# A change to a kernel

A Trainium2 kernel in raw Bass. Each change is traced through the code before it is run; then its result is given, and at the end why.

## The inputs

The reference program's inputs, by name, type and shape:

~~~text
x: float32 [64, 64, 128]
ctx_1024: float32 [64, 64, 128]
mask_SxS2_bk0: bool [64, 64]
L0_xattn_Wq: float32 [128, 128]
L0_xattn_Wk: float32 [128, 128]
L0_xattn_Wv: float32 [128, 128]
L0_xattn_Wo: float32 [128, 128]
L0_ffn_ln_g: float32 [128]
L0_ffn_ln_b: float32 [128]
L0_ffn_Wr: float32 [128, 7]
L0_ffn_W1: float32 [7, 128, 512]
L0_ffn_W3: float32 [7, 128, 512]
L0_ffn_W2: float32 [7, 512, 128]
L0_ffn_W1s: float32 [128, 512]
L0_ffn_W3s: float32 [128, 512]
L0_ffn_W2s: float32 [512, 128]
~~~

## The kernel

This version passes the check below. Parts that the changes do not touch are left out, as marked.

~~~python
from contextlib import ExitStack
import concourse.bass as bass
from concourse import mybir
F32 = mybir.dt.float32
F16 = mybir.dt.float16
BF16 = mybir.dt.bfloat16
I32 = mybir.dt.int32
U32 = mybir.dt.uint32
U8 = mybir.dt.uint8
ALU = mybir.AluOpType
ACT = mybir.ActivationFunctionType
X = mybir.AxisListType.X
P = 128
EPS = 1e-5
CAPACITY_TOKENS = 4 * 256
TOP_K = 2
BANKS = 8
BANK = 512
def at_least(engine, semaphore, value):
    if isinstance(value, int) and value <= 0:
        return
    engine.wait_ge(semaphore, value)
# ... lines 23 to 25 left out
    def then(self, instruction):
        self.count += 1
        instruction.then_inc(self.semaphore, 1)
        self.engine.wait_ge(self.semaphore, self.count)
def xattn_moe(nc, x, ctx, mask, wq, wk, wv, wo, ln_g, ln_b, wr, w1, w3, w2, w1s, w3s, w2s, normed, out):
    B, S, D = x.shape
    T = B * S
    NT = T // P
    H = 16
    HD = D // H
    SCALE = float(HD) ** -0.5
    E, _, F = w1.shape
    FB = F // P
    CAP = -(-5 * CAPACITY_TOKENS * TOP_K // (4 * E))
    EB = -(-CAP // P)
    NB = E * EB
    G = P // 32
    J = H // G
    HH = H // 2
    CH = 4
    NC = NT // CH
# ... lines 47 to 51 left out
    with ExitStack() as stack:
        def sb(name, shape, dtype=F32):
            return stack.enter_context(nc.sbuf_tensor(name, shape, dtype))
        def sem(name):
            return stack.enter_context(nc.semaphore(name))
        bank = [stack.enter_context(nc.psum_tensor(f"bank{i}", [P, BANK], F32)) for i in range(BANKS)]
        w_raw = sb("w_raw", [P, 4, P])
        w_t = sb("w_t", [P, 4, P])
        wr_sb = sb("wr_sb", [P, E])
        w1_sb = sb("w1_sb", [P, E + 1, F])
        w3_sb = sb("w3_sb", [P, E + 1, F])
        w2_sb = sb("w2_sb", [P, E + 1, FB, D])
        g_col = sb("g_col", [P, 1])
        b_col = sb("b_col", [P, 1])
        ident = sb("ident", [P, P])
# ... lines 67 to 73 left out
        p_index = sb("p_index", [P, 1], I32)
        p_head = sb("p_head", [P, 1], I32)
        p_head_f = sb("p_head_f", [P, 1])
        x_sb = sb("x_sb", [P, NT, D])
# ... lines 78 to 81 left out
        moments = sb("moments", [P, NT, 2])
        rstd = sb("rstd", [P, NT])
        shift = sb("shift", [P, NT])
# ... lines 85 to 94 left out
        probs = sb("probs", [P, 2, 2, HH * S])
        probs_t = sb("probs_t", [P, 2, HH // 2, P])
        att_sum = sb("att_sum", [P, H])
        att_inv = sb("att_inv", [P, H])
# ... lines 99 to 105 stand in the diff
        by_index = sb("by_index", [P, E])
        e_index = sb("e_index", [P, E])
        top = sb("top", [P, TOP_K, NT])
        eq = sb("eq", [P, NT, E])
        rest = sb("rest", [P, NT, E])
        pick = sb("pick", [P, NT])
        one_hot = sb("one_hot", [P, CT, E])
        one_hot_b = sb("one_hot_b", [P, CT, E], BF16)
        upto = sb("upto", [P, P], BF16)
        ones_b = sb("ones_b", [P, P], BF16)
        zeros = sb("zeros", [P, CT])
        totals = sb("totals", [P, CT, E])
        running = sb("running", [P, CT, E])
        place = sb("place", [P, CT, E])
# ... lines 120 to 126 stand in the diff
        blk_b = sb("blk_b", [P, CT], BF16)
# ... lines 128 to 134 stand in the diff
        lane = sb("lane", [P, P], BF16)
        blocks = sb("blocks", [P, NB], BF16)
        at_lane = sb("at_lane", [P, 2, LC, P], BF16)
        at_block = sb("at_block", [P, LC, NB], BF16)
        carried = sb("carried", [P, 2, LC, VALS, NB], BF16)
        table = sb("table", [P, VALS, NB])
        used = sb("used", [P, NB])
        token = sb("token", [P, NB])
        spare = sb("spare", [P, NB])
        slot_gate = sb("slot_gate", [P, NB])
        from_row = sb("from_row", [P, NB], I32)
        to_row = sb("to_row", [P, NB], I32)
        p_index_f = sb("p_index_f", [P, 1])
        tile_index = sb("tile_index", [P, NT], I32)
        iota_i = sb("iota_i", [P, P], I32)
        zero_rows = sb("zero_rows", [P, D])
        xe = sb("xe", [P, NB, D])
        xe_t = sb("xe_t", [P, 2, EB, P])
        silu = sb("silu", [P, 2, CH * P])
        gated = sb("gated", [P, 2, FB, CH * P])
        ye = sb("ye", [P, 2, EB, D])
# ... lines 156 to 159 left out
        experts_loaded = sem("experts_loaded")
        ctx_loaded = [sem("ctx_loaded0"), sem("ctx_loaded1")]
        pool_consts = sem("pool_consts")
        pool_step = sem("pool_step")
        dve_step = sem("dve_step")
# ... lines 165 to 169 left out
        xc_ready = sem("xc_ready")
        qk_projected = sem("qk_projected")
        qk_high = sem("qk_high")
        qk_low = sem("qk_low")
# ... lines 174 to 179 stand in the diff
        max_ready = sem("max_ready")
        shift_ready = sem("shift_ready")
        exp_ready = sem("exp_ready")
        p_transposed = sem("p_transposed")
# ... lines 184 to 191 left out
        stats_ready = sem("stats_ready")
        x1_kept = sem("x1_kept")
        t_ready = sem("t_ready")
# ... lines 195 to 201 stand in the diff
        gate_exp = sem("gate_exp")
        onehot_ready = sem("onehot_ready")
        counted = sem("counted")
        carried_ready = sem("carried_ready")
        tabled = sem("tabled")
        table_ready = sem("table_ready")
        gathered = [sem(f"gathered{e}") for e in range(E)]
        up_done = sem("up_done")
        silu_ready = sem("silu_ready")
        gated_ready = sem("gated_ready")
        down_done = sem("down_done")
        summed = sem("summed")
        zero_ready = sem("zero_ready")
# ... lines 215 to 224 stand in the diff
                    before[i]()
                step(i, i % 2)
            with engine.Fori(LOOP_FROM // 2, LOOP_TO // 2, 1) as pair:
# ... lines 228 to 233 stand in the diff
        @block.sync
        def _(sp):
            q = NT // 4
            for n, w in enumerate((wq, wk, wv, wo)):
                sp.dma_start(w_raw[:, n, :], w).then_inc(w_loaded, 16)
            sp.dma_start(x_sb[:, 0:q, :], x_tiles[:, 0:q, :]).then_inc(x_loaded[0], 16)
            for n in range(2):
                sp.dma_start(ctx_sb[:, n, :], ctx_rows[n * P:(n + 1) * P, :]).then_inc(ctx_loaded[n], 16)
                sp.dma_start(mask_u8[n * S:(n + 1) * S, :], mask).then_inc(small_loaded, 16)
            for n in range(1, 4):
                sp.dma_start(x_sb[:, n * q:(n + 1) * q, :], x_tiles[:, n * q:(n + 1) * q, :]).then_inc(x_loaded[1], 16)
            sp.dma_start(g_col[:, :], ln_g.rearrange("(p a) -> p a", a=1)).then_inc(small_loaded, 16)
            sp.dma_start(b_col[:, :], ln_b.rearrange("(p a) -> p a", a=1)).then_inc(small_loaded, 16)
            sp.dma_start(wr_sb[:, :], wr).then_inc(small_loaded, 16)
            sp.dma_start(w1_sb[:, E, :], w1s).then_inc(shared_loaded, 16)
            sp.dma_start(w3_sb[:, E, :], w3s).then_inc(shared_loaded, 16)
            sp.dma_start(w2_sb[:, E, :, :], w2s.rearrange("(f p) d -> p f d", p=P)).then_inc(shared_loaded, 16)
            with sp.Fori(1, NT // 2, 1) as pair:
                for par in range(2):
# ... lines 253 to 262 stand in the diff
                    sp.wait_ge(t_ready, n + (par + 1))
                    sp.dma_start(normed_tiles[:, bass.ds((n + par) * CH, CH), :], t_sb[:, par, :, :])\
                      .then_inc(t_stored[par], 16)
            sp.wait_ge(zero_ready, 1)
            sp.dma_start(out[T:T + P, :], zero_rows[:, :]).then_inc(out_stored, 16)
            with sp.Fori(0, NC, 1) as c:
                sp.wait_ge(summed, c + 1)
                sp.dma_start(out_tiles[:, bass.ds(c * CH, CH), :], x_sb[:, bass.ds(c * CH, CH), :]).then_inc(out_stored, 16)
            sp.wait_ge(scattered, 16 * EB * E)
        @block.gpsimd
        def _(pool):
            def const(ins):
                ins.then_inc(pool_step, 1)
# ... lines 276 to 282 left out
            pool.affine_select(out=ident[:, :], in_=ident[:, :], compare_op=ALU.not_equal, fill=1.0, base=0,
                               pattern=[[-1, P]], channel_multiplier=1).then_inc(pool_consts, 1)
# ... lines 285 to 296 left out
            pool.affine_select(out=upto[:, :], in_=upto[:, :], compare_op=ALU.is_ge, fill=0.0, base=0,
                               pattern=[[1, P]], channel_multiplier=-1).then_inc(pool_consts, 1)
            pool.iota(j_index[:], pattern=[[1, J], [0, P]], base=0, channel_multiplier=0).then_inc(pool_consts, 1)
            pool.iota(p_index[:, :], pattern=[[0, 1]], base=0, channel_multiplier=1).then_inc(pool_consts, 1)
            pool.iota(iota_i[:, :], pattern=[[1, P]], base=0, channel_multiplier=0).then_inc(pool_consts, 1)
            pool.iota(tile_index[:, :], pattern=[[1, NT]], base=1, channel_multiplier=0).then_inc(pool_consts, 1)
            pool.memset(ones_b[:, :], 1.0).then_inc(pool_consts, 1)
            pool.memset(zeros[:, :], 0.0).then_inc(pool_consts, 1)
            pool.memset(zero_rows[:, :], 0.0).then_inc(zero_ready, 1)
            def keep_tile(n, par):
                at_least(pool, stats_ready, n + 1)
                pool.tensor_copy(x_sb[:, bass.ds(n, 1), :].rearrange("p a d -> p (a d)"), x1_now[:, par, :])
                pool.tensor_copy(stats_all[:, bass.ds(n, 1), :].rearrange("p a d -> p (a d)"), stats_now[:, par, :])\
                    .then_inc(x1_kept, 1)
            with pool.Fori(0, NT // 2, 1) as pair:
                keep_tile(pair * 2, 0)
                keep_tile(pair * 2 + 1, 1)
            pool.wait_ge(table_ready, 1)
            for par in range(2):
                pool.wait_ge(t_stored[par], 16 * (NC // 2))
            for e in range(E):
                for k in range(EB):
                    s = e * EB + k
                    pool.indirect_dma_start(xe[:, s, :], None, normed,
                                            bass.IndirectOffsetOnAxis(ap=from_row[:, s:s + 1].bitcast(U32), axis=0))\
                        .then_inc(gathered[e], 16)
# ... lines 323 to 331 stand in the diff
        @block.tensor
        def _(pe):
            pe.wait_ge(pool_consts, 1)
            pe.wait_ge(w_loaded, 64)
            for n in range(4):
                ins = pe.transpose(bank[0][:, n * P:(n + 1) * P], w_raw[:, n, :], ident[:, :])
            ins.then_inc(w_transposed, 1)
            pe.wait_ge(pool_consts, POOL_CONSTS)
            pe.wait_ge(mask_ready, 1)
            pe.wait_ge(w_ready, 1)
            def transpose_inputs(n, par):
                at_least(pe, qk_low, n)
                pe.wait_ge(ctx_loaded[par], (n // 2 + 1) * 16 if isinstance(n, int) else (n - par) * 8 + 16)
                at_least(pe, xn_ready, n + 1)
                pe.transpose(bank[2][:, 0:P], xn[:, par, :], ident[:, :])
                pe.transpose(bank[2][:, P:2 * P], ctx_sb[:, par, :], ident[:, :]).then_inc(xc_transposed, 1)
# ... lines 348 to 352 left out
            def project_v(n, par):
                at_least(pe, v_placed, n * 2)
                for b in range(2):
                    for half in range(2):
                        ins = pe.matmul(bank[3][half * S:(half + 1) * S, b * P:(b + 1) * P],
# ... lines 358 to 382 left out
            def weigh_values(n, par, half):
# ... lines 384 to 387 left out
                W = 2 * (HD + 1)
                for c in range(HH // 2):
                    pair = half * (HH // 2) + c
                    for b in range(2):
                        ins = pe.matmul(bank[6][b * S:(b + 1) * S, pair * W:(pair + 1) * W],
# ... lines 393 to 405 left out
            def step(i, par):
# ... lines 407 to 423 left out
                    project_out(i - 2)
                if live(i - 1):
                    weigh_values(i - 1, 1 - par, 1)
# ... lines 427 to 506 stand in the diff
                for k in range(EB):
                    ins = pe.transpose(bank[7][:, k * P:(k + 1) * P], xe[:, e * EB + k, :], ident[:, :])
                ins.then_inc(xe_transposed, 1)
# ... lines 510 to 526 stand in the diff
            act.activation(w_t[:, :, :], bank[0][:, :].rearrange("p (n m) -> p n m", n=4), ACT.Copy).then_inc(w_ready, 1)
            def normalise(n, par):
                if isinstance(n, int) and n in (0, NT // 4):
                    act.wait_ge(x_scaled, 1 + n // (NT // 4))
                at_least(act, xc_transposed, n - 1)
                act.activation(xn[:, par, :], x_sb[:, bass.ds(n, 1), :].rearrange("p a d -> p (a d)"), ACT.Identity,
                               scale=rstd[:, bass.ds(n, 1)], bias=shift[:, bass.ds(n, 1)]).then_inc(xn_ready, 1)
# ... lines 534 to 550 left out
            def spread_q_high(n, par):
                at_least(act, scored, n * 2 - 2)
                at_least(act, qk_high, n + 1)
                for g in range(G):
                    rows = slice(g * 32, (g + 1) * 32)
                    ins = act.activation(q_masked[rows, par, 0, g, :], qk_parts[rows, 0, 0, :], ACT.Copy)
                ins.then_inc(q_high_spread, 1)
            def exponentials(n, par, half):
                at_least(act, shift_ready, n * 2 + (half + 1))
                act.activation(probs[:, par, half, :], shifted[:, half, :, :].rearrange("p h k -> p (h k)"), ACT.Exp,
                               scale=SCALE).then_inc(exp_ready, 1)
            def place_values(n, par):
                at_least(act, v_projected, n + 1)
                for half in range(2):
                    rows = slice(half * S, (half + 1) * S)
                    ins = act.activation(
                        v_block[rows, par, :, :, half, 0:HD].rearrange("p b h d -> p (b h) d"),
                        bank[3][rows, 0:2 * P].rearrange("p (h a d) -> p h a d", a=2, d=HD)[:, :, half, :], ACT.Copy)
                    ins.then_inc(v_placed, 1)
            def step(i, par):
# ... lines 571 to 584 left out
                if live(i - 1):
                    copy_probs(i - 1, 1)
                if live(i + 3):
# ... lines 588 to 615 stand in the diff
            then = chain.then
            def inverse_root(out_, v, scratch):
                then(dve.tensor_scalar(out_.bitcast(I32), v.bitcast(I32), 1, None, ALU.logical_shift_right))
                then(dve.tensor_scalar(out_.bitcast(I32), out_.bitcast(I32), -1.0, float(0x5f3759df), ALU.mult, ALU.add))
                for _ in range(3):
                    then(dve.tensor_tensor(scratch, out_, out_, ALU.mult))
                    then(dve.tensor_tensor(scratch, scratch, v, ALU.mult))
                    then(dve.tensor_scalar(scratch, scratch, -0.5, 1.5, ALU.mult, ALU.add))
                    then(dve.tensor_tensor(out_, out_, scratch, ALU.mult))
# ... lines 625 to 628 left out
            dve.wait_ge(pool_consts, POOL_CONSTS)
# ... lines 630 to 635 left out
            def moments_of(tiles):
                even, odd = stats_all[:, tiles, 1], stats_all[:, tiles, 4]
                mean, var, scratch = moments[:, tiles, 0], moments[:, tiles, 1], newton[:, tiles]
                then(dve.tensor_tensor(var, stats_all[:, tiles, 2], stats_all[:, tiles, 5], ALU.add))
                then(dve.tensor_tensor(scratch, even, odd, ALU.subtract))
                then(dve.tensor_tensor(scratch, scratch, scratch, ALU.mult))
                then(dve.scalar_tensor_tensor(out=var, in0=scratch, scalar=D / 4.0, in1=var, op0=ALU.mult, op1=ALU.add))
                then(dve.tensor_scalar(var, var, 1.0 / D, None, ALU.mult))
                then(dve.tensor_tensor(scratch, even, odd, ALU.add))
                then(dve.tensor_scalar(mean, scratch, 0.5, None, ALU.mult))
            def scale_and_shift(tiles, factor, constant):
                then(dve.tensor_scalar(variance[:, tiles], moments[:, tiles, 1], factor, constant, ALU.mult, ALU.add))
                inverse_root(rstd[:, tiles], variance[:, tiles], newton[:, tiles])
                return dve.scalar_tensor_tensor(out=shift[:, tiles], in0=moments[:, tiles, 0], scalar=-1.0,
                                                in1=rstd[:, tiles], op0=ALU.mult, op1=ALU.mult)
            def scale_inputs(first, last, loads):
                dve.wait_ge(x_loaded[loads], 16 * (loads * 2 + 1))
                for n in range(first, last):
                    ins = dve.bn_stats(stats_all[:, n, :], x_sb[:, n, :])
                then(ins)
                tiles = slice(first, last)
                moments_of(tiles)
                scale_and_shift(tiles, 1.0, EPS).then_inc(x_scaled, 1)
# ... lines 659 to 698 left out
            def add_residual(n, par):
                at_least(dve, att_projected, n + 1)
                at_least(dve, x1_kept, n - 1)
                dve.tensor_tensor(x1_now[:, par, :], x_sb[:, bass.ds(n, 1), :].rearrange("p a d -> p (a d)"),
                                  bank[7][:, P:2 * P], ALU.add).then_inc(x1_ready, 1)
# ... lines 704 to 706 left out
            def step(i, par):
# ... lines 708 to 723 left out
                if live(i - 3):
                    take_stats(i - 3, 1 - par)
                if live(i):
# ... lines 727 to 772 stand in the diff
                    source = rest
# ... lines 774 to 838 stand in the diff
                then(dve.tensor_scalar(used[:, :], table[:, 0, :], 0.5, None, ALU.is_gt))
                then(dve.scalar_tensor_tensor(out=token[:, :], in0=table[:, 0, :], scalar=float(P), in1=table[:, 1, :],
                                              op0=ALU.mult, op1=ALU.add))
                then(dve.tensor_scalar(token[:, :], token[:, :], -float(P), 0.0, ALU.add, ALU.max))
                then(dve.tensor_copy(from_row[:, :], token[:, :]))
                then(dve.tensor_scalar(spare[:, :], p_index_f[:, 0:1].to_broadcast([P, NB]), float(T), None, ALU.add))
                then(dve.tensor_tensor(token[:, :], token[:, :], spare[:, :], ALU.subtract))
                then(dve.tensor_tensor(token[:, :], token[:, :], used[:, :], ALU.mult))
# ... lines 847 to 904 stand in the diff
    import numpy as np
    import concourse.bacc as bacc
    from concourse.bass_utils import run_bass_kernel_spmd
    given = [x, ctx_1024, mask_SxS2_bk0, L0_xattn_Wq, L0_xattn_Wk, L0_xattn_Wv, L0_xattn_Wo, L0_ffn_ln_g, L0_ffn_ln_b,
             L0_ffn_Wr, L0_ffn_W1, L0_ffn_W3, L0_ffn_W2, L0_ffn_W1s, L0_ffn_W3s, L0_ffn_W2s]
    names = ["x", "ctx", "mask", "wq", "wk", "wv", "wo", "ln_g", "ln_b", "wr", "w1", "w3", "w2", "w1s", "w3s", "w2s"]
# ... lines 911 to 916 left out
    B, S, D = x.shape
# ... lines 918 to 922 left out
~~~

## The check

Each version is built for the chip and then run in the instruction-level simulator with its race detector on. The run must end, and the outputs must be finite and agree with the reference within bounds. A version can fail by a data race, a semaphore race, a deadlock, NaN or inf, wrong values, a read of memory that it has not written, or a refusal by the build. The simulator fills memory that was never written with NaN and refuses most reads of bytes that still belong to an earlier tile. The race detector takes semaphore waits and drains, with what follows from them, as order. Queue order serves between TensorE's matmuls and transposes, except in the row-tile case below; on another engine it does not order a compute instruction's write after an earlier compute instruction's read, whatever the distance. It also counts as data races, when nothing orders them, two engines on one PSUM bank and 32-partition quadrant, reads included; two matmuls from different row tiles of one tiling mode into one bank and quadrant; and two Pool instructions in which different Q7 cores both read or both write the same 16 partitions, the cores being counted from each operand's start partition. A wait on an engine's compute instruction covers its earlier compute instructions. Most reads of SBUF or PSUM bytes last written under another tensor's name are refused, padding included.

## Change 1, to the kernel above

~~~diff
--- before.py
+++ after.py
@@ -99,7 +99,6 @@
         att = sb("att", [P, H, HD])
         att_t = sb("att_t", [P, P])
         t_sb = sb("t_sb", [P, 2, CH, D])
-        h_now = sb("h_now", [P, 2, CH * P])
         h_t = sb("h_t", [P, NT * P])
         logits = sb("logits", [P, NT, E])
         CT = TOP_K * NT
@@ -120,7 +119,6 @@
         rank = sb("rank", [P, CT])
         expert = sb("expert", [P, CT])
         past1 = sb("past1", [P, CT])
-        blk = sb("blk", [P, CT])
         lo = sb("lo", [P, CT])
         keep = sb("keep", [P, CT])
         lo_b = sb("lo_b", [P, CT], BF16)
@@ -128,7 +126,7 @@
         gates = sb("gates", [P, TOP_K, NT])
         gate_e = sb("gate_e", [P, NT])
         gate_d = sb("gate_d", [P, NT])
-        LC = 16
+        LC = 8
         VALS = 5
         vals = sb("vals", [P, CT, VALS], BF16)
         gate_rest = sb("gate_rest", [P, CT])
@@ -174,6 +172,7 @@
         qk_masked = sem("qk_masked")
         q_high_spread = sem("q_high_spread")
         x_scaled = sem("x_scaled")
+        t_scaled = sem("t_scaled")
         v_projected = sem("v_projected")
         v_placed = sem("v_placed")
         scored = sem("scored")
@@ -195,7 +194,6 @@
         t_stored = [sem("t_stored0"), sem("t_stored1")]
         t_transposed = sem("t_transposed")
         h_ready = sem("h_ready")
-        h_kept = sem("h_kept")
         routed = sem("routed")
         logits_ready = sem("logits_ready")
         gate_exp_in = sem("gate_exp_in")
@@ -215,10 +213,16 @@
         out_stored = sem("out_stored")
         xe_transposed = sem("xe_transposed")
         xe_ready = sem("xe_ready")
+        ye_ready = sem("ye_ready")
         scattered = sem("scattered")
+        COUNT_SLOT = 10
+        TABLE_SLOT = 18
+        def down_bank(n, k):
+            return bank[k][:, 0:P] if n == NC + E - 1 else bank[4 + n % 2][:, k * P:(k + 1) * P]
         block = stack.enter_context(nc.Block())
         FIRST, LAST = -3, NT + 3
         LOOP_FROM, LOOP_TO = 4, NT - 4
+        SPLIT = 24
         def pipeline(engine, step, before=None):
             for i in range(FIRST, LOOP_FROM):
                 if before and i in before:
@@ -228,6 +232,8 @@
                 step(pair * 2, 0)
                 step(pair * 2 + 1, 1)
             for i in range(LOOP_TO, LAST):
+                if before and i in before:
+                    before[i]()
                 step(i, i % 2)
         def live(n):
             return not isinstance(n, int) or 0 <= n < NT
@@ -253,10 +259,6 @@
                     n = pair * 2 + par
                     sp.wait_ge(xc_transposed, n - 1)
                     sp.dma_start(ctx_sb[:, par, :], ctx_rows[bass.ds(n * P, P), :]).then_inc(ctx_loaded[par], 16)
-            for e in range(E):
-                sp.dma_start(w1_sb[:, e, :], w1[e]).then_inc(experts_loaded, 16)
-                sp.dma_start(w3_sb[:, e, :], w3[e]).then_inc(experts_loaded, 16)
-                sp.dma_start(w2_sb[:, e, :, :], w2[e].rearrange("(f p) d -> p f d", p=P)).then_inc(experts_loaded, 16)
             with sp.Fori(0, NC // 2, 1) as pair:
                 n = pair * 2
                 for par in range(2):
@@ -323,9 +325,9 @@
             pool.wait_ge(out_stored, 16 * (NC + 1))
             for e in range(E):
                 at_least(pool, scattered, 16 * EB * e)
-                pool.wait_ge(summed, NC + e + 1)
                 for k in range(EB):
                     s = e * EB + k
+                    pool.wait_ge(ye_ready, s + 1)
                     pool.indirect_dma_start(out, bass.IndirectOffsetOnAxis(ap=to_row[:, s:s + 1].bitcast(U32), axis=0),
                                             ye[:, e % 2, k, :], None, compute_op=ALU.add).then_inc(scattered, 16)
         POOL_CONSTS = 1 + 8 + G + 1 + 4 + 2
@@ -427,80 +429,72 @@
                 if live(i + 1):
                     project_v(i + 1, 1 - par)
             pipeline(pe, step)
-            def to_hidden(c, par):
+            def to_hidden(c):
                 pe.wait_ge(t_ready, c + 1)
-                at_least(pe, h_kept, c - 1)
+                at_least(pe, h_ready, c - 1)
                 for k in range(CH):
-                    ins = pe.transpose(bank[par][:, k * P:(k + 1) * P], t_sb[:, par, k, :], ident[:, :])
+                    ins = pe.transpose(bank[5 + c % 2][:, k * P:(k + 1) * P], t_sb[:, c % 2, k, :], ident[:, :])
                 ins.then_inc(t_transposed, 1)
-            def route(c, par):
+            def route(c):
                 pe.wait_ge(h_ready, c + 1)
-                at_least(pe, logits_ready, c - 1)
+                at_least(pe, logits_ready, c)
                 for k in range(CH):
-                    ins = pe.matmul(bank[2 + par][:, k * E:(k + 1) * E], h_now[:, par, k * P:(k + 1) * P], wr_sb[:, :],
+                    t = c * CH + k
+                    ins = pe.matmul(bank[7][:, k * E:(k + 1) * E], h_t[:, t * P:(t + 1) * P], wr_sb[:, :],
                                     start=True, stop=True)
                 ins.then_inc(routed, 1)
-            to_hidden(0, 0)
-            to_hidden(1, 1)
-            for par in range(2):
-                route(par, par)
-                to_hidden(par + 2, par)
-            with pe.Fori(1, NC // 2 - 1, 1) as pair:
-                c = pair * 2
-                for par in range(2):
-                    route(c + par, par)
-                    to_hidden(c + (par + 2), par)
-            route(NC - 2, 0)
-            route(NC - 1, 1)
             def count_choices():
                 pe.wait_ge(onehot_ready, 1)
                 flat = one_hot_b[:, :, :].rearrange("p c e -> p (c e)")
                 pe.matmul(bank[6][:, 0:CT * E], upto[:, :], flat, start=True, stop=True)
                 pe.matmul(bank[7][:, 0:CT * E], ones_b[:, :], flat, start=True, stop=True).then_inc(counted, 1)
-            def fill_table():
-                for ct in range(CT):
-                    if ct % LC == 0:
-                        pe.wait_ge(carried_ready, ct // LC + 1)
+            def fill_table(part):
+                pe.wait_ge(carried_ready, part + 1)
+                for ct in range(part * LC, (part + 1) * LC):
                     half = ct // LC % 2
                     ins = pe.matmul(bank[6][:, 0:VALS * NB], at_lane[:, half, ct % LC, :],
                                     carried[:, half, ct % LC, :, :].rearrange("p v n -> p (v n)"),
                                     start=(ct == 0), stop=(ct == CT - 1))
-                    if ct % LC == LC - 1:
-                        ins.then_inc(tabled, 1)
+                ins.then_inc(tabled, 1)
             def up(n, f, e, rhs):
                 at_least(pe, gated_ready, n * FB + (f - 1))
                 a, width = 2 * (f % 2), rhs.shape[1]
                 pe.matmul(bank[a][:, 0:width], w1_sb[:, e, f * P:(f + 1) * P], rhs, start=True, stop=True)
                 pe.matmul(bank[a + 1][:, 0:width], w3_sb[:, e, f * P:(f + 1) * P], rhs, start=True, stop=True)\
                   .then_inc(up_done, 1)
-            def down(n, par, e, tiles):
-                pe.wait_ge(gated_ready, n * FB + FB)
-                at_least(pe, summed, n - 1)
-                for k in range(tiles):
-                    for f in range(FB):
-                        ins = pe.matmul(bank[4 + par][:, k * P:(k + 1) * P], gated[:, par, f, k * P:(k + 1) * P],
-                                        w2_sb[:, e, f, :], start=(f == 0), stop=(f == FB - 1))
+            def down(n, k, e, tiles):
+                if k >= tiles:
+                    return
+                if k == 0:
+                    pe.wait_ge(gated_ready, n * FB + FB)
+                    at_least(pe, summed, min(n - 1, NC))
+                    at_least(pe, ye_ready, (n - 1 - NC) * EB)
+                for f in range(FB):
+                    ins = pe.matmul(down_bank(n, k), gated[:, n % 2, f, k * P:(k + 1) * P],
+                                    w2_sb[:, e, f, :], start=(f == 0), stop=(f == FB - 1))
                 ins.then_inc(down_done, 1)
-            def shared_unit(n, par, first=False):
-                rhs = h_t[:, bass.ds(n * CH * P, CH * P)]
-                up(n, 0, E, rhs)
-                up(n, 1, E, rhs)
-                if not first:
-                    down(n - 1, 1 - par, E, CH)
-                up(n, 2, E, rhs)
-                up(n, 3, E, rhs)
+            def shared_slot(n, f):
+                up(n, f, E, h_t[:, n * CH * P:(n + 1) * CH * P])
+                if n:
+                    down(n - 1, f, E, CH)
+            to_hidden(0)
+            to_hidden(1)
             pe.wait_ge(shared_loaded, 48)
-            pe.wait_ge(h_kept, NC)
-            count_choices()
-            shared_unit(0, 0, first=True)
-            shared_unit(1, 1)
-            shared_unit(2, 0)
-            fill_table()
-            shared_unit(3, 1)
-            with pe.Fori(2, NC // 2, 1) as pair:
-                n = pair * 2
-                shared_unit(n, 0)
-                shared_unit(n + 1, 1)
+            pe.wait_ge(h_ready, 1)
+            for f in range(FB):
+                shared_slot(0, f)
+                for c in range(2 * f, 2 * f + 2):
+                    route(c)
+                    if c + 2 < NC:
+                        to_hidden(c + 2)
+            for n in range(1, NC):
+                for f in range(FB):
+                    slot = n * FB + f
+                    shared_slot(n, f)
+                    if slot == COUNT_SLOT:
+                        count_choices()
+                    if TABLE_SLOT <= slot < TABLE_SLOT + CT // LC:
+                        fill_table(slot - TABLE_SLOT)
             def transpose_slots(e):
                 pe.wait_ge(gathered[e], 16 * EB)
                 at_least(pe, xe_ready, e)
@@ -510,17 +504,14 @@
             pe.wait_ge(experts_loaded, 48 * E)
             transpose_slots(0)
             for e in range(E):
-                n = NC + e
                 pe.wait_ge(xe_ready, e + 1)
-                rhs = xe_t[:, e % 2, :, :].rearrange("p k n -> p (k n)")
-                up(n, 0, e, rhs)
-                up(n, 1, e, rhs)
-                down(n - 1, (n - 1) % 2, e - 1 if e else E, EB if e else CH)
-                up(n, 2, e, rhs)
-                up(n, 3, e, rhs)
+                for f in range(FB):
+                    up(NC + e, f, e, xe_t[:, e % 2, :, :].rearrange("p k n -> p (k n)"))
+                    down(NC + e - 1, f, e - 1 if e else E, EB if e else CH)
                 if e + 1 < E:
                     transpose_slots(e + 1)
-            down(NC + E - 1, (NC + E - 1) % 2, E - 1, EB)
+            for k in range(EB):
+                down(NC + E - 1, k, E - 1, EB)
         @block.scalar
         def _(act):
             act.wait_ge(w_transposed, 1)
@@ -588,28 +579,44 @@
                     normalise(i + 3, 1 - par)
                 if live(i):
                     exponentials(i, par, 0)
-            pipeline(act, step)
-            act.wait_ge(pool_consts, POOL_CONSTS)
-            with act.Fori(0, NC // 2, 1) as pair:
-                c = pair * 2
-                for par in range(2):
-                    act.wait_ge(h_ready, c + (par + 1))
-                    act.activation(h_t[:, bass.ds((c + par) * CH * P, CH * P)], bank[par][:, :], ACT.Identity,
-                                   scale=g_col[:, :], bias=b_col[:, :]).then_inc(h_kept, 1)
+            def load_experts():
+                for e in range(E):
+                    act.dma_start(w1_sb[:, e, :], w1[e]).then_inc(experts_loaded, 16)
+                    act.dma_start(w3_sb[:, e, :], w3[e]).then_inc(experts_loaded, 16)
+                    act.dma_start(w2_sb[:, e, :, :], w2[e].rearrange("(f p) d -> p f d", p=P)).then_inc(experts_loaded, 16)
+            pipeline(act, step, {0: load_experts})
+            def normalise_chunk(c):
+                if c * CH in (0, SPLIT):
+                    act.wait_ge(t_scaled, 1 + (c * CH) // SPLIT)
+                at_least(act, t_transposed, c - 1)
+                at_least(act, t_stored[c % 2], c // 2 * 16)
+                for t in range(c * CH, (c + 1) * CH):
+                    ins = act.activation(t_sb[:, c % 2, t % CH, :], x_sb[:, t, :], ACT.Identity,
+                                         scale=rstd[:, t:t + 1], bias=shift[:, t:t + 1])
+                ins.then_inc(t_ready, 1)
+            def silu_slot(n, f, width):
+                act.wait_ge(up_done, n * FB + (f + 1))
+                at_least(act, gated_ready, n * FB + (f - 1))
+                act.activation(silu[:, f % 2, 0:width], bank[2 * (f % 2)][:, 0:width], ACT.Silu)\
+                   .then_inc(silu_ready, 1)
+            normalise_chunk(0)
+            normalise_chunk(1)
+            normalise_chunk(2)
+            for f in range(FB):
+                silu_slot(0, f, CH * P)
+                for c in range(2 * f + 3, min(2 * f + 5, NC)):
+                    normalise_chunk(c)
+            with act.Fori(1, 3, 1) as n:
+                for f in range(FB):
+                    silu_slot(n, f, CH * P)
             act.wait_ge(gate_exp_in, 1)
             act.activation(gate_e[:, :], gate_d[:, :], ACT.Exp).then_inc(gate_exp, 1)
-            def silu_unit(n, width):
+            with act.Fori(3, NC, 1) as n:
                 for f in range(FB):
-                    act.wait_ge(up_done, n * FB + (f + 1))
-                    at_least(act, gated_ready, n * FB + (f - 1))
-                    act.activation(silu[:, f % 2, 0:width], bank[2 * (f % 2)][:, 0:width], ACT.Silu)\
-                       .then_inc(silu_ready, 1)
-            for n in range(2):
-                silu_unit(n, CH * P)
-            with act.Fori(2, NC, 1) as n:
-                silu_unit(n, CH * P)
+                    silu_slot(n, f, CH * P)
             for e in range(E):
-                silu_unit(NC + e, EB * P)
+                for f in range(FB):
+                    silu_slot(NC + e, f, EB * P)
         @block.vector
         def _(dve):
             chain = Chain(dve, dve_step)
@@ -727,46 +734,23 @@
                     subtract_max(i, 0)
                     find_max(i, 1)
                     subtract_max(i, 1)
-            pipeline(dve, step, {-1: lambda: scale_inputs(NT // 4, NT, 1)})
-            dve.wait_ge(x1_kept, NT)
-            moments_of(slice(0, NT))
-            then(scale_and_shift(slice(0, NT), 1.0 + EPS, EPS * EPS))
-            def normalise_chunk(c, par):
-                at_least(dve, t_transposed, c - 1)
-                at_least(dve, t_stored[par], (c // 2) * 16 if isinstance(c, int) else (c - par) * 8)
-                for k in range(CH):
-                    ins = dve.tensor_scalar(t_sb[:, par, k, :],
-                                            x_sb[:, bass.ds(c * CH + k, 1), :].rearrange("p a d -> p (a d)"),
-                                            moments[:, bass.ds(c * CH + k, 1), 0:1].rearrange("p a b -> p (a b)"),
-                                            rstd[:, bass.ds(c * CH + k, 1)], ALU.subtract, ALU.mult)
-                ins.then_inc(t_ready, 1)
-            def scale_chunk(c, par):
-                at_least(dve, t_transposed, c + 1)
-                at_least(dve, routed, c - 1)
-                dve.tensor_scalar(h_now[:, par, :], bank[par][:, :], g_col[:, 0:1], b_col[:, 0:1], ALU.mult, ALU.add)\
-                   .then_inc(h_ready, 1)
-            def keep_logits(c, par):
-                at_least(dve, routed, c + 1)
-                dve.tensor_copy(logits[:, bass.ds(c * CH, CH), :],
-                                bank[2 + par][:, 0:CH * E].rearrange("p (k e) -> p k e", k=CH)).then_inc(logits_ready, 1)
-            normalise_chunk(0, 0)
-            normalise_chunk(1, 1)
-            scale_chunk(0, 0)
-            scale_chunk(1, 1)
-            with dve.Fori(1, NC // 2, 1) as pair:
-                c = pair * 2
-                for par in range(2):
-                    normalise_chunk(c + par, par)
-                    keep_logits(c + (par - 2), par)
-                    scale_chunk(c + par, par)
-            keep_logits(NC - 2, 0)
-            keep_logits(NC - 1, 1)
-            dve.wait_ge(logits_ready, NC)
-            then(dve.tensor_copy(e_index[:, :], iota_i[:, 0:E]))
-            then(dve.tensor_scalar(by_index[:, :], e_index[:, :], -1.0, float(E), ALU.mult, ALU.add))
+            def scale_tokens(first, last):
+                dve.wait_ge(x1_kept, last)
+                moments_of(slice(first, last))
+                scale_and_shift(slice(first, last), 1.0 + EPS, EPS * EPS).then_inc(t_scaled, 1)
+            pipeline(dve, step, {-1: lambda: scale_inputs(NT // 4, NT, 1), NT + 1: lambda: scale_tokens(0, SPLIT)})
+            scale_tokens(SPLIT, NT)
+            def scale_chunk(c):
+                dve.wait_ge(t_transposed, c + 1)
+                dve.tensor_scalar(h_t[:, c * CH * P:(c + 1) * CH * P], bank[5 + c % 2][:, :], g_col[:, 0:1],
+                                  b_col[:, 0:1], ALU.mult, ALU.add).then_inc(h_ready, 1)
+            def keep_logits(c):
+                dve.wait_ge(routed, c + 1)
+                dve.tensor_copy(logits[:, c * CH:(c + 1) * CH, :],
+                                bank[7][:, 0:CH * E].rearrange("p (k e) -> p k e", k=CH)).then_inc(logits_ready, 1)
             spread = [P, NT, E]
-            source = logits
-            for c in range(TOP_K):
+            def largest(c):
+                source = logits
                 if c:
                     then(dve.scalar_tensor_tensor(out=rest[:, :, :], in0=one_hot[:, 0:NT, :], scalar=-3e38,
                                                   in1=logits[:, :, :], op0=ALU.mult, op1=ALU.add))
@@ -774,65 +758,77 @@
                 then(dve.tensor_reduce(top[:, c, :], source[:, :, :], X, ALU.max))
                 then(dve.tensor_tensor(eq[:, :, :], source[:, :, :], top[:, c, :].unsqueeze(2).to_broadcast(spread),
                                        ALU.is_equal))
+            def choose(c):
                 then(dve.tensor_tensor(eq[:, :, :], eq[:, :, :], by_index[:, :].unsqueeze(1).to_broadcast(spread), ALU.mult))
                 then(dve.tensor_reduce(pick[:, :], eq[:, :, :], X, ALU.max))
                 then(dve.tensor_tensor(one_hot[:, c * NT:(c + 1) * NT, :], eq[:, :, :],
                                        pick[:, :].unsqueeze(2).to_broadcast(spread), ALU.is_equal))
-            dve.tensor_copy(one_hot_b[:, :, :], one_hot[:, :, :]).then_inc(onehot_ready, 1)
-            dve.tensor_tensor(gate_d[:, :], top[:, 1, :], top[:, 0, :], ALU.subtract).then_inc(gate_exp_in, 1)
-            def rank_choices():
-                dve.wait_ge(counted, 1)
-                then(dve.tensor_copy(totals[:, :, :], bank[7][:, 0:CT * E].rearrange("p (c e) -> p c e", e=E)))
-                for e in range(E):
-                    then(dve.tensor_tensor_scan(running[:, :, e], totals[:, :, e], zeros[:, :], 0.0, ALU.add, ALU.add))
+            def pass_choices():
+                dve.tensor_copy(one_hot_b[:, :, :], one_hot[:, :, :]).then_inc(onehot_ready, 1)
+                dve.tensor_tensor(gate_d[:, :], top[:, 1, :], top[:, 0, :], ALU.subtract).then_inc(gate_exp_in, 1)
+            def index_tables():
+                then(dve.tensor_copy(e_index[:, :], iota_i[:, 0:E]))
+                then(dve.tensor_scalar(by_index[:, :], e_index[:, :], -1.0, float(E), ALU.mult, ALU.add))
+                for c in range(TOP_K):
+                    then(dve.tensor_copy(vals[:, c * NT:(c + 1) * NT, 0], tile_index[:, :]))
+                then(dve.tensor_copy(p_index_f[:, :], p_index[:, :]))
+                then(dve.tensor_copy(vals[:, :, 1], p_index_f[:, 0:1].to_broadcast([P, CT])))
+                then(dve.tensor_copy(lane[:, :], iota_i[:, :]))
+                then(dve.tensor_copy(blocks[:, :], iota_i[:, 0:NB]))
+            def sum_tiles(experts):
+                if 0 in experts:
+                    dve.wait_ge(counted, 1)
+                    then(dve.tensor_copy(totals[:, :, :], bank[7][:, 0:CT * E].rearrange("p (c e) -> p c e", e=E)))
+                for e in experts:
+                    ins = dve.tensor_tensor_scan(running[:, :, e], totals[:, :, e], zeros[:, :], 0.0, ALU.add, ALU.add)
+                then(ins)
+            def place_choices():
                 then(dve.tensor_tensor(running[:, :, :], running[:, :, :], totals[:, :, :], ALU.subtract))
                 then(dve.tensor_tensor(place[:, :, :], bank[6][:, 0:CT * E].rearrange("p (c e) -> p c e", e=E),
                                        running[:, :, :], ALU.add))
+            def rank_choices():
                 then(dve.tensor_tensor(place[:, :, :], place[:, :, :], one_hot[:, :, :], ALU.mult))
                 then(dve.tensor_reduce(rank[:, :], place[:, :, :], X, ALU.add))
+            def name_experts():
                 then(dve.tensor_tensor(running[:, :, :], one_hot[:, :, :],
                                        e_index[:, :].unsqueeze(1).to_broadcast([P, CT, E]), ALU.mult))
                 then(dve.tensor_reduce(expert[:, :], running[:, :, :], X, ALU.add))
-                then(dve.tensor_scalar(keep[:, :], rank[:, :], float(CAP), None, ALU.is_le))
+            def locate_slots():
+                dve.tensor_scalar(keep[:, :], rank[:, :], float(CAP), None, ALU.is_le)
                 then(dve.tensor_scalar(past1[:, :], rank[:, :], float(P), None, ALU.is_gt))
                 for k in range(2, EB):
                     then(dve.scalar_tensor_tensor(out=past1[:, :], in0=rank[:, :], scalar=float(k * P),
                                                   in1=past1[:, :], op0=ALU.is_gt, op1=ALU.add))
-                then(dve.scalar_tensor_tensor(out=blk_b[:, :], in0=expert[:, :], scalar=float(EB), in1=past1[:, :],
-                                              op0=ALU.mult, op1=ALU.add))
+                dve.scalar_tensor_tensor(out=blk_b[:, :], in0=expert[:, :], scalar=float(EB), in1=past1[:, :],
+                                         op0=ALU.mult, op1=ALU.add)
                 then(dve.scalar_tensor_tensor(out=lo[:, :], in0=past1[:, :], scalar=-float(P), in1=rank[:, :],
                                               op0=ALU.mult, op1=ALU.add))
                 then(dve.tensor_tensor(lo[:, :], lo[:, :], keep[:, :], ALU.mult))
                 then(dve.tensor_scalar(lo_b[:, :], lo[:, :], -1.0, None, ALU.add))
+            def weigh_choices():
                 dve.wait_ge(gate_exp, 1)
                 then(dve.tensor_scalar(gate_d[:, :], gate_e[:, :], 1.0, None, ALU.add))
                 then(dve.reciprocal(gates[:, 0, :], gate_d[:, :]))
                 then(dve.tensor_tensor(gates[:, 1, :], gate_e[:, :], gates[:, 0, :], ALU.mult))
+            def split_gates():
                 flat = gates[:, :, :].rearrange("p c t -> p (c t)")
                 then(dve.tensor_copy(vals[:, :, 2], flat))
                 then(dve.tensor_tensor(gate_rest[:, :], flat, vals[:, :, 2], ALU.subtract))
                 then(dve.tensor_copy(vals[:, :, 3], gate_rest[:, :]))
                 then(dve.tensor_tensor(gate_rest[:, :], gate_rest[:, :], vals[:, :, 3], ALU.subtract))
                 then(dve.tensor_copy(vals[:, :, 4], gate_rest[:, :]))
-                for c in range(TOP_K):
-                    then(dve.tensor_copy(vals[:, c * NT:(c + 1) * NT, 0], tile_index[:, :]))
-                then(dve.tensor_copy(p_index_f[:, :], p_index[:, :]))
-                then(dve.tensor_copy(vals[:, :, 1], p_index_f[:, 0:1].to_broadcast([P, CT])))
-                then(dve.tensor_copy(lane[:, :], iota_i[:, :]))
-                then(dve.tensor_copy(blocks[:, :], iota_i[:, 0:NB]))
-            def carry_values(parts):
-                for c in (part * LC for part in parts):
-                    w, half = slice(c, c + LC), c // LC % 2
-                    at_least(dve, tabled, c // LC - 1)
-                    dve.tensor_tensor(at_lane[:, half, :, :], lane[:, :].unsqueeze(1).to_broadcast([P, LC, P]),
-                                      lo_b[:, w].unsqueeze(2).to_broadcast([P, LC, P]), ALU.is_equal)
-                    at_least(dve, carried_ready, c // LC)
-                    then(dve.tensor_tensor(at_block[:, :, :], blocks[:, :].unsqueeze(1).to_broadcast([P, LC, NB]),
-                                           blk_b[:, w].unsqueeze(2).to_broadcast([P, LC, NB]), ALU.is_equal))
-                    dve.tensor_tensor(carried[:, half, :, :, :],
-                                      at_block[:, :, :].unsqueeze(2).to_broadcast([P, LC, VALS, NB]),
-                                      vals[:, w, :].unsqueeze(3).to_broadcast([P, LC, VALS, NB]), ALU.mult)\
-                       .then_inc(carried_ready, 1)
+            def carry_values(part):
+                w, half = slice(part * LC, (part + 1) * LC), part % 2
+                at_least(dve, tabled, part - 1)
+                at_least(dve, carried_ready, part)
+                dve.tensor_tensor(at_lane[:, half, :, :], lane[:, :].unsqueeze(1).to_broadcast([P, LC, P]),
+                                  lo_b[:, w].unsqueeze(2).to_broadcast([P, LC, P]), ALU.is_equal)
+                then(dve.tensor_tensor(at_block[:, :, :], blocks[:, :].unsqueeze(1).to_broadcast([P, LC, NB]),
+                                       blk_b[:, w].unsqueeze(2).to_broadcast([P, LC, NB]), ALU.is_equal))
+                dve.tensor_tensor(carried[:, half, :, :, :],
+                                  at_block[:, :, :].unsqueeze(2).to_broadcast([P, LC, VALS, NB]),
+                                  vals[:, w, :].unsqueeze(3).to_broadcast([P, LC, VALS, NB]), ALU.mult)\
+                   .then_inc(carried_ready, 1)
             def read_table():
                 dve.wait_ge(tabled, CT // LC)
                 then(dve.tensor_copy(table[:, :, :], bank[6][:, 0:VALS * NB].rearrange("p (v n) -> p v n", v=VALS)))
@@ -847,58 +843,95 @@
                 then(dve.tensor_tensor(to_row[:, :], token[:, :], spare[:, :], ALU.add))
                 then(dve.tensor_tensor(slot_gate[:, :], table[:, 2, :], table[:, 3, :], ALU.add))
                 dve.tensor_tensor(slot_gate[:, :], slot_gate[:, :], table[:, 4, :], ALU.add).then_inc(table_ready, 1)
-            def gate_units(n, par, fs, width):
-                for f in fs:
-                    dve.wait_ge(silu_ready, n * FB + (f + 1))
-                    at_least(dve, down_done, n - 1)
-                    dve.tensor_tensor(gated[:, par, f, 0:width], silu[:, f % 2, 0:width],
-                                      bank[2 * (f % 2) + 1][:, 0:width], ALU.mult).then_inc(gated_ready, 1)
-            def add_shared(n, par):
-                dve.wait_ge(down_done, n + 1)
-                rows = x_sb[:, bass.ds(n * CH, CH), :]
-                dve.tensor_tensor(rows, rows, bank[4 + par][:, :].rearrange("p (k d) -> p k d", k=CH), ALU.add)\
+            def gate_slot(n, f, width):
+                dve.wait_ge(silu_ready, n * FB + (f + 1))
+                at_least(dve, down_done, down_count(n - 1))
+                dve.tensor_tensor(gated[:, n % 2, f, 0:width], silu[:, f % 2, 0:width],
+                                  bank[2 * (f % 2) + 1][:, 0:width], ALU.mult).then_inc(gated_ready, 1)
+            def down_count(units):
+                return min(units, NC) * CH + max(units - NC, 0) * EB
+            def add_shared(n):
+                dve.wait_ge(down_done, down_count(n + 1))
+                rows = x_sb[:, n * CH:(n + 1) * CH, :]
+                dve.tensor_tensor(rows, rows, bank[4 + n % 2][:, :].rearrange("p (k d) -> p k d", k=CH), ALU.add)\
                    .then_inc(summed, 1)
-            def shared_unit(n, par, first=False):
-                gate_units(n, par, (0, 1), CH * P)
-                if not first:
-                    add_shared(n - 1, 1 - par)
-                gate_units(n, par, (2, 3), CH * P)
-            shared_unit(0, 0, first=True)
+            scale_chunk(0)
+            scale_chunk(1)
+            index_tables()
+            for f in range(FB):
+                for c in range(2 * f + 2, min(2 * f + 4, NC)):
+                    keep_logits(c - 2)
+                    scale_chunk(c)
+                gate_slot(0, f, CH * P)
+            keep_logits(NC - 2)
+            keep_logits(NC - 1)
+            gate_slot(1, 0, CH * P)
+            dve.wait_ge(logits_ready, NC)
+            largest(0)
+            gate_slot(1, 1, CH * P)
+            choose(0)
+            gate_slot(1, 2, CH * P)
+            largest(1)
+            gate_slot(1, 3, CH * P)
+            choose(1)
+            gate_slot(2, 0, CH * P)
+            add_shared(0)
+            pass_choices()
+            gate_slot(2, 1, CH * P)
+            gate_slot(2, 2, CH * P)
+            sum_tiles(range(0, 3))
+            gate_slot(2, 3, CH * P)
+            sum_tiles(range(3, E))
+            gate_slot(3, 0, CH * P)
+            add_shared(1)
+            place_choices()
+            gate_slot(3, 1, CH * P)
             rank_choices()
-            shared_unit(1, 1)
-            carry_values((0, 1))
-            shared_unit(2, 0)
-            carry_values((2, 3))
-            shared_unit(3, 1)
-            read_table()
-            with dve.Fori(2, NC // 2, 1) as pair:
-                n = pair * 2
-                shared_unit(n, 0)
-                shared_unit(n + 1, 1)
+            name_experts()
+            gate_slot(3, 2, CH * P)
+            locate_slots()
+            gate_slot(3, 3, CH * P)
+            weigh_choices()
+            split_gates()
+            for slot in range(4 * FB, 6 * FB):
+                gate_slot(slot // FB, slot % FB, CH * P)
+                if slot % FB == 0:
+                    add_shared(slot // FB - 2)
+                carry_values(slot - 4 * FB)
+            for slot in range(6 * FB, NC * FB):
+                gate_slot(slot // FB, slot % FB, CH * P)
+                if slot % FB == 0:
+                    add_shared(slot // FB - 2)
+                if slot == 6 * FB + 2:
+                    read_table()
             def scale_slots(e):
                 dve.wait_ge(xe_transposed, e + 1)
+                at_least(dve, up_done, (NC + e - 1) * FB)
                 dve.tensor_scalar(xe_t[:, e % 2, :, :], bank[7][:, 0:EB * P].rearrange("p (k n) -> p k n", k=EB),
                                   g_col[:, 0:1], b_col[:, 0:1], ALU.mult, ALU.add).then_inc(xe_ready, 1)
+            def gate_output(e, k):
+                n = NC + e
+                dve.wait_ge(down_done, down_count(n) + k + 1)
+                at_least(dve, scattered, 16 * EB * (e - 1))
+                s = e * EB + k
+                dve.tensor_scalar(ye[:, e % 2, k, :], down_bank(n, k), slot_gate[:, s:s + 1], None,
+                                  ALU.mult).then_inc(ye_ready, 1)
             def gate_outputs(e):
-                n = NC + e
-                dve.wait_ge(down_done, n + 1)
-                at_least(dve, scattered, 16 * EB * (e - 1))
                 for k in range(EB):
-                    ins = dve.tensor_scalar(ye[:, e % 2, k, :], bank[4 + n % 2][:, k * P:(k + 1) * P],
-                                            slot_gate[:, e * EB + k:e * EB + k + 1], None, ALU.mult)
-                ins.then_inc(summed, 1)
+                    gate_output(e, k)
             dve.wait_ge(table_ready, 1)
             scale_slots(0)
             for e in range(E):
                 n = NC + e
-                gate_units(n, n % 2, (0, 1), EB * P)
-                if e:
-                    gate_outputs(e - 1)
-                else:
-                    add_shared(NC - 1, (NC - 1) % 2)
-                gate_units(n, n % 2, (2, 3), EB * P)
+                for f in range(FB):
+                    gate_slot(n, f, EB * P)
+                    if f == 0 and e < 2:
+                        add_shared(NC - 2 + e)
+                    if f == 0 and e >= 2:
+                        gate_outputs(e - 2)
                 if e + 1 < E:
                     scale_slots(e + 1)
+            gate_outputs(E - 2)
             gate_outputs(E - 1)
 def kernel(x, ctx_1024, mask_SxS2_bk0, L0_xattn_Wq, L0_xattn_Wk, L0_xattn_Wv, L0_xattn_Wo, L0_ffn_ln_g, L0_ffn_ln_b,
            L0_ffn_Wr, L0_ffn_W1, L0_ffn_W3, L0_ffn_W2, L0_ffn_W1s, L0_ffn_W3s, L0_ffn_W2s):
~~~

### Trace

1. Hunks in diff order.
   - `h_now`, `blk` and `h_kept` go, and `LC` falls from 16 to 8.
   - `t_scaled`, `ye_ready`, `down_bank` and the slot constants are new. `pipeline` runs hooks in its tail too.
   - The expert weight DMAs move from SP to ACT.
   - Pool scatters wait on `ye_ready` per block.
   - PE: `to_hidden` uses banks 5/6, `route` uses bank 7, `down` runs one tile per slot, and count and table work sits at slots 10 and 18 to 25.
   - ACT takes over `normalise_chunk`.
   - DVE writes `h_t`, and the router work is cut up between gate slots.
   - Expert outputs are delayed by two units.
   
   The printed slices fit D=128, NT=32, NC=8, FB=4, E=8, CAP=320, EB=3, NB=24, CT=64. SBUF use shrinks.

2. Does `scale_tokens(0, SPLIT)` overwrite `rstd` while ACT still reads it for attention? It runs before step 33 and waits `x1_kept` 24. Tile 23's residual descends from its `xn_ready`, and a wait covers ACT's earlier instructions. Slices 0:24 and 24:32 are disjoint, so tiles 24 and up are untouched. `moments` was last read by `scale_inputs`, whose `x_scaled` leads through ACT to `x1_kept`. The hook key 33 lies in `range(28, 35)`. Closed.

3. ACT `normalise_chunk`: c=0 waits `t_scaled` 1, and c=6 (6*4=24) waits 2, which follows `x1_kept` 32. So the `x_sb` tiles from Pool are ordered. Buffer c%2 waits `t_transposed` c-1 and `t_stored` 16*(c//2): c=2 needs 1 and 16, c=7 needs 6 and 48. These are the uses two chunks back. Activation with pointer scale and bias is the form attention already uses.

4. Do banks 5, 6 and 7 still have attention readers? PE reaches `to_hidden(0)` after its last step, hence after `project_out(31)`. Some attention lines are left out, but that projection consumes tile 31's scores, probabilities and weighted values, whose evacuations feed it. Bank 7's last reader, `add_residual(31)`, precedes `scale_tokens(SPLIT, NT)` through `x1_kept` 32. `route(0)` waits `h_ready` 1, which DVE raises later. No conflict shows in the printed lines.

5. Startup run for a cycle.
   - PE: hidden 0, hidden 1, up(0,0), route 0, hidden 2, route 1, hidden 3.
   - ACT: chunks 0, 1, 2, silu 0, chunks 3, 4. Silu 0 needs only up(0,0).
   - DVE: scale 0, 1, keep 0, scale 2, keep 1, scale 3, gate 0.
   - f=1: route 3 needs `logits_ready` 3, from keep 2 after gate 0, whose silu is already possible.
   - f=2: up(0,2) needs gated 1; route 5 needs keep 4, after gate 1, which is ready.
   - f=3: route 7 needs keep 6, after gate(0,3), whose up was issued before route 6.
   
   `to_hidden(c)` waits `h_ready` c-1, so the bank has been read; `route(c)` waits `logits_ready` c for bank 7. Every wait is met.

6. Middle units. `up` at slot s waits gated s-1, so slot s-2's banks and silu half are free. `down(n,0)` waits gated 4n+4 and summed n-1; `add_shared(n-2)` ran at unit n slot 0. `gate_slot(n)` waits `down_count(n-1)`: for n=2 that is 4, all raised during PE unit 1. Bank 5 first takes `down(1)` at slot 8, after `h_ready` 8 was consumed by `route(7)`.

7. Router work. `count_choices` after slot 10 needs `onehot_ready`, which DVE raises after gate(2,0) and `add_shared(0)`. The latter needs `down_done` 4 from unit 1. DVE waits `counted` only after gate(2,2), whose up precedes the count on PE. ACT waits `gate_exp_in` after unit 2; it was raised before gate(2,1). Bank 6 was last read by `scale_chunk(7)` and bank 7 by `keep_logits(7)`, both covered by those waits.

8. Pieces without `then`. In `locate_slots`, `keep` and `blk_b` are unwaited, but a following `then` covers earlier DVE instructions before any reader. `sum_tiles` scans write distinct columns and the last is waited. `largest(1)` sets `source` locally to `rest`. `index_tables` writes `by_index`, `vals` 0 and 1, `lane` and `blocks` before their readers, and `p_index_f` before `read_table`. `blk` has no printed reader left.

9. Table. DVE `carry_values(p)` at slot 16+p waits tabled p-1; PE filled part p-2 after slot 16+p's ups, needing carried p-1. First: p=0,1 wait nothing on PE. p=2 at slot 18 needs fill 0, which needs carried 1. Last: fill 7 at slot 25 needs carry 7 at slot 23, and `read_table` sits at slot 26 with tabled 8. `at_block` is single, guarded by `carried_ready` part. Bank 6 has one start at ct=0, and no other group enters it; `place_choices` read it before `carry_values(0)`.

10. Experts. e=0: `down(7)` into bank 5 needs summed 6, raised at slot 28. e=1: `down(8)` into bank 4 needs summed 7 from `add_shared(6)` at e=0. e=2: `down(9)` needs 8, from e=1. e=3: `down(10)` needs `ye_ready` 3, from `gate_outputs(0)` at e=2. `scale_slots(2)` needs `up_done` 36, so expert 0 has read `xe_t[0]`.

11. Does `gate_output(e, k)` read a bank still being written for k+1? In the loop, gate(NC+e,0) has waited for all of unit NC+e-2. For expert 6, after the loop, gate(15,3) needed up(15,3), which PE issues after `down(14,2)`; matmuls complete in order, as the Trainium skill's TensorE page states. Expert 7 uses `bank[k]`, one bank per tile, with gated 64 proving banks 0 to 3 read; `ye_ready` 18 comes from `gate_outputs(5)`. No collision.

12. Scatters. Pool issues expert e only after scattered 48e, so DVE's wait for 48(e-1) before rewriting `ye[e % 2]` cannot be met by other increments. `ye_ready` s+1 orders each block. Pool's `out_stored` 144 needs summed 8, reached at e=1, before `gate_outputs(2)` first waits on scattered at e=4. No cycle.

13. Moved loads and removed waits. Expert DMAs from ACT still make 24*16=384=48*E, and write regions nobody else touches. The dropped ACT wait on `pool_consts` guarded no operand that ACT's new lines read: `g_col` and `b_col` are now read on DVE, where the old `scale_chunk` also read them. The line waiting for `small_loaded` is left out.

14. Weighing: no fault was followed to failure. The riskiest access is the final `gate_outputs(E - 2)` reading bank 4 beside late downs, closed by `dve.wait_ge(silu_ready, n * FB + (f + 1))` for unit 15. The forecast is a pass, with residual risk in unseen attention lines.

Verdict before the run: it passes the check (chance of passing: 86 in 100).

### Result

The version passed the check.

## Why change 1 passed

A near version failed with a data race:

~~~text
RaceCondition: Single-core race (core 0)
READ(logits) without proper synchronization with prior op WRITE(logits) which is DVE instruction #542, but this READ is only synchronized with DVE instructions through #541.
Prior Instruction I-3136 : DVE TensorCopy wait:S[routed]>=8 out=[dt.float32@logits_set+196:[[224, 128], [1, 28]]] in=[dt.float32@bank7_set:[[512, 128], [1, 28]]]  update:S[logits_ready]++1
Current Instruction I-3139 : DVE TensorReduce out=[dt.float32@top_set:[[64, 128], [1, 32]]] in=[dt.float32@logits_set:[[224, 128], [7, 32], [1, 7]]] op=AluOpType.max axis=AxisListType.X  update:S[dve_step]++1
~~~

From that version to this one:

~~~diff
--- before.py
+++ after.py
@@ -120,5 +120,4 @@
         expert = sb("expert", [P, CT])
         past1 = sb("past1", [P, CT])
-        blk = sb("blk", [P, CT])
         lo = sb("lo", [P, CT])
         keep = sb("keep", [P, CT])
@@ -868,4 +867,5 @@
             keep_logits(NC - 1)
             gate_slot(1, 0, CH * P)
+            dve.wait_ge(logits_ready, NC)
             largest(0)
             gate_slot(1, 1, CH * P)
~~~

The easiest place to break is DVE reading its own result. `keep_logits` writes `logits` and signals only `logits_ready`, while `then` counts `dve_step`, and no `then` stands between the last copy and the first read in `largest(0)`, so there the chain says nothing about that copy. `dve.wait_ge(logits_ready, NC)` ahead of `largest(0)` supplies the order.

The near version lacks that wait. Its message names I-3136, the copy with `wait:S[routed]>=8` into offset 196, which is chunk 7's 28 values (7*28), and I-3139, the max reduce that updates `dve_step`. The reduce is covered only through #541; the copy is #542. Earlier chunks are likely covered through `route`: it waits `logits_ready` at c before raising the `routed` count that `keep_logits(c)` awaits. Chunk 7 has no later route. The removed `blk` buffer plays no part.

The old kernel held the same wait after its last `keep_logits`. The change re-placed it behind `gate_slot(1, 0, CH * P)`.

The rule, from the message and the Trainium skill's VectorE page, is that same-engine read-after-write on DVE, with no explicit drain between, needs a semaphore. That page also reports that one intervening DVE op removed the stale reads it measured, and the gate multiply stands between these two instructions. Stale data on a chip is therefore unclear; not run.

The trace in hindsight. The forecast was right, but no step tests the `logits` hand-off. Step 8 surveys "Pieces without `then`" yet omits `keep_logits` into `largest(0)`, and `dve.wait_ge(logits_ready, NC)` is never cited.

The message's 224 = 32*7 gives E=7, so several numbers are false.
- Step 1, "E=8, CAP=320", "NB=24": 7, 366, 21; EB stays 3.
- Step 11, "expert 6", "gate(15,3)", "up(15,3)", "`down(14,2)`", "gated 64", "`ye_ready` 18 comes from `gate_outputs(5)`": expert 5, gate(14,3), up(14,3), `down(13,2)`, 60, and 15 from `gate_outputs(4)`. Its "Expert 7" is 6.
- Step 13, "24*16=384": 21*16=336.
- Step 14, "bank 4" and "unit 15": bank 5, unit 14.

The arguments survive with these values. E=8 was a guess. Steps 4 and 13 leaned on left-out lines; the pass settles those doubts for the simulator.

To carry over. When DVE work is re-interleaved and some writes signal a semaphore other than the chain's own, check that each DVE read of such a write comes after a wait that covers it (on that semaphore, on a later DVE compute instruction, or through another engine) or an explicit drain, above all for the last chunk, which here no later cross-engine handshake covers.
